# A change to a kernel

A Trainium2 kernel in raw Bass for eight cores. Each change is traced through the code before it is run; then its result is given, and at the end why.

## The inputs

From the reference program:

~~~python
kernel_name = 'mk_seq_preln_d1_jaxref_2048_2ab35a'
def setup_inputs(seed: int = 0):
    np.random.seed(seed)
    _w = jnp.asarray
    def _L0_attn_setup():
        import jax, jax.numpy as jnp
        import numpy as np
        D_MODEL = 2048
        N_QUERY = 4
        N_HEAD = 8
        D_HEAD = D_MODEL // (N_QUERY * N_HEAD)
        D_KV = D_HEAD * N_HEAD
        BATCH, SEQ = (2, 2048)
        key = jax.random.key(seed)
        ks = jax.random.split(key, 5)
        w_scale = 1.0 / np.sqrt(D_MODEL).astype(np.float32)
        x = jax.random.normal(ks[0], (BATCH, SEQ, D_MODEL), jnp.float32)
        Wq = jax.random.normal(ks[1], (D_MODEL, D_MODEL), jnp.float32) * w_scale
        Wk = jax.random.normal(ks[2], (D_KV, D_MODEL), jnp.float32) * w_scale
        Wv = jax.random.normal(ks[3], (D_KV, D_MODEL), jnp.float32) * w_scale
        memory = jax.random.normal(ks[4], (D_KV, D_KV), jnp.float32) * 0.02
        memory_norm = jnp.ones((D_KV, 1), jnp.float32)
        memory_weight = jnp.ones((1,), jnp.float32)
        return dict(x=x, Wq=Wq, Wk=Wk, Wv=Wv, memory=memory, memory_norm=memory_norm, memory_weight=memory_weight)
    _L0_attn_in = _L0_attn_setup()
    def _L0_ffn_setup():
        import jax, jax.numpy as jnp
        import numpy as np
        HIDDEN = 2048
        INTER = 8192
        B, S = (4, 1024)
        def _qmatmul(x, w_int8, scale):
            y = jnp.einsum('bsh,ho->bso', x, w_int8.astype(x.dtype))
            return y * scale
        key = jax.random.key(seed)
        ks = jax.random.split(key, 7)
        x = jax.random.normal(ks[0], (B, S, HIDDEN), dtype=jnp.float32)
        w_gate = jax.random.randint(ks[1], (HIDDEN, INTER), -128, 128, dtype=jnp.int32).astype(jnp.int8)
        w_up = jax.random.randint(ks[2], (HIDDEN, INTER), -128, 128, dtype=jnp.int32).astype(jnp.int8)
        w_down = jax.random.randint(ks[3], (INTER, HIDDEN), -128, 128, dtype=jnp.int32).astype(jnp.int8)
        s_gate = jax.random.uniform(ks[4], (INTER,), dtype=jnp.float32) * 0.02 + 0.001
        s_up = jax.random.uniform(ks[5], (INTER,), dtype=jnp.float32) * 0.02 + 0.001
        s_down = jax.random.uniform(ks[6], (HIDDEN,), dtype=jnp.float32) * 0.02 + 0.001
        return {'x': x, 'w_gate': w_gate, 'w_up': w_up, 'w_down': w_down, 's_gate': s_gate, 's_up': s_up, 's_down': s_down}
    _L0_ffn_in = _L0_ffn_setup()
    _d = {
        "L0_attn_x": _L0_attn_in["x"],
        "L0_attn_Wq": _L0_attn_in["Wq"],
        "L0_attn_Wk": _L0_attn_in["Wk"],
        "L0_attn_Wv": _L0_attn_in["Wv"],
        "L0_attn_memory": _L0_attn_in["memory"],
        "L0_attn_memory_norm": _L0_attn_in["memory_norm"],
        "L0_attn_memory_weight": _L0_attn_in["memory_weight"],
        "L0_ffn_w_gate": _L0_ffn_in["w_gate"],
        "L0_ffn_w_up": _L0_ffn_in["w_up"],
        "L0_ffn_w_down": _L0_ffn_in["w_down"],
        "L0_ffn_s_gate": _L0_ffn_in["s_gate"],
        "L0_ffn_s_up": _L0_ffn_in["s_up"],
        "L0_ffn_s_down": _L0_ffn_in["s_down"],
    }
    _x0 = _d["L0_attn_x"]
    _d["L0_attn_x"] = jax.random.normal(jax.random.fold_in(jax.random.key(seed), 1), (4, 2048, 2048), dtype=_x0.dtype)
    del _x0
    return _d
~~~

## The kernel

This version passes the check below. Parts that the changes do not touch are left out, as marked.

~~~python
import contextlib
import numpy as np
import ml_dtypes
import concourse.bass as bass
import concourse.mybir as mybir
from concourse.bass_utils import run_bass_kernel_spmd
F32 = mybir.dt.float32
BF16 = mybir.dt.bfloat16
I8 = mybir.dt.int8
I32 = mybir.dt.int32
AF = mybir.ActivationFunctionType
ALU = mybir.AluOpType
AX = mybir.AxisListType
BF = ml_dtypes.bfloat16
D = 2048
INTER = 8192
EPS = 1e-5
RD = 1.0 / 2048.0
HALF_EXP = 0x1FBD1DF5
BOUND = -1.05 / 8.0
SEM_NAMES = (
    "const", "wv", "wk", "memw", "xs0", "xs1", "xs2", "x1a", "x1b", "out",
    "ring0", "ring1", "ring2", "ring3",
    "bn", "sqrt", "apply", "tr", "trev", "kv", "kvfree", "ksq", "qsq", "vinit", "wcol", "csu",
    "fdone", "ffree", "bias", "sc", "ex", "av", "avfree", "num", "rcp", "pt", "padd", "stat",
    "emin", "eexp", "sigma", "tm", "var2", "sqrt2", "ln2", "th", "fuse", "y", "dve", "pool", "accz",
)
MEM_AT = {6: (0, 0), 9: (0, 1), 12: (0, 2), 15: (0, 3), 22: (1, 0), 25: (1, 1), 28: (1, 2), 31: (1, 3)}
ELU_AT = {p - 1: m for p, m in MEM_AT.items()}
STAT_AT = {7: (0, 0), 10: (0, 1), 13: (0, 2), 16: (0, 3), 23: (1, 0), 26: (1, 1), 29: (1, 2)}
LS_AT = 17
LN2_AT = (18, 19, 20)
V_LS = 24
V_LN = 28
def group_size(key):
    return {"q": 16, "g": 16, "u": 16, "d": 16, "md": 4, "mf": 4}.get(key[0], 1)
def pair_groups(P):
    b, i2 = divmod(P, 16)
    j = i2 + 2
    m = MEM_AT.get(P)
    md = [("md",) + m] if m else []
    mf = [("mf",) + m + (fc,) for fc in range(4)] if m else []
    if b == 0 and j < 16:
        return ([("qn", j - 1, 1)] + md + [("q", j, 0)] + mf[0:2] + [("q", j, 1)] + mf[2:4] + [("qn", j, 0)])
    if P == 14:
        return [("qn", 15, 1)]
    if P == LS_AT:
        return [("ls", 0, 0), ("ls", 0, 1)]
    return md + mf
def ffn_groups(b):
    out = []
    for qt in range(4):
        for it in range(16):
            out += [("g", b, qt, it), ("u", b, qt, it)]
        out += [("d", b, qt, dch) for dch in range(16)]
    return out
PRO_KN = [("kn", m) for m in range(10)]
POST = [("q", 0, 0), ("kn", 10), ("q", 0, 1), ("kn", 11), ("kn", 12), ("qn", 0, 0), ("q", 1, 0), ("kn", 13),
        ("kn", 14), ("kn", 15), ("q", 1, 1), ("qn", 0, 1), ("qn", 1, 0)]
PAIRS = [pair_groups(P) for P in range(32)]
FFN = [ffn_groups(0), ffn_groups(1)]
FFN_ORDER = FFN[0][:V_LS] + [("ls", 1, 0), ("ls", 1, 1)] + FFN[0][V_LS:] + FFN[1]
ORDER = PRO_KN + POST + [g for p in PAIRS for g in p] + FFN_ORDER
GI = {g: i for i, g in enumerate(ORDER)}
FV = {g: v for v, g in enumerate(FFN[0] + FFN[1])}
QI = {(j, b): 2 * j + b for j in range(16) for b in range(2)}
MI = {m: i for i, m in enumerate(MEM_AT.values())}
def steps_of(groups):
    parts = [(g, c) for g in groups for c in range(group_size(g))]
    n = len(parts)
    return [parts[k * n // 16:(k + 1) * n // 16] for k in range(16)]
FILL = [steps_of(p) for p in PAIRS]
DONE = [[g for g, c in FILL[P][k] if c == group_size(g) - 1] for P in range(32) for k in range(16)]
def av_step(kt):
    return {11: 14, 12: 15, 13: 15, 14: 16, 15: 17}.get(kt, kt + 4)
AV_AT = {}
# ... lines 77 to 79 left out
KV = []
for _i in range(16):
    KV.append(("v", _i))
    if _i % 4 == 3:
        KV += [("k", _i // 4, kc) for kc in range(4)]
KVI = {g: i for i, g in enumerate(KV)}
def unit_of(key):
    return key[1] if key[0] == "q" else 16 + FV[key]
def slot_of(unit):
    return (unit + 2) % 4
def freed_by(unit):
    return ("q", unit, 1) if unit < 16 else (FFN[0] + FFN[1])[unit - 16]
def build_nc():
    nc = bass.Bass("TRN2", target_bir_lowering=False)
    x_d = nc.dram_tensor("x", [2048, D], F32, kind="ExternalInput").ap()
    xt_d = nc.dram_tensor("xt", [16, 128, 1024], F32, kind="ExternalInput").ap()
    wqt_d = nc.dram_tensor("wqt", [16, 128, 2048], F32, kind="ExternalInput").ap()
    wkt_d = nc.dram_tensor("wkt", [4, 128, 2048], F32, kind="ExternalInput").ap()
    wvt_d = nc.dram_tensor("wvt", [128, 8192], F32, kind="ExternalInput").ap()
    mem_d = nc.dram_tensor("memi", [128, 2048], F32, kind="ExternalInput").ap()
    mnorm_d = nc.dram_tensor("mnorm", [128, 512], F32, kind="ExternalInput").ap()
    mw_d = nc.dram_tensor("mw", [128, 1], F32, kind="ExternalInput").ap()
    wf_d = nc.dram_tensor("wf8", [192, 128, 2048], I8, kind="ExternalInput").ap()
    sg_d = nc.dram_tensor("sg", [128, 64], F32, kind="ExternalInput").ap()
    su_d = nc.dram_tensor("su", [128, 64], F32, kind="ExternalInput").ap()
    sd_d = nc.dram_tensor("sd", [128, 16], F32, kind="ExternalInput").ap()
    eyeb_d = nc.dram_tensor("eyeb", [128, 128], BF16, kind="ExternalInput").ap()
    blk_d = nc.dram_tensor("blk", [128, 128], BF16, kind="ExternalInput").ap()
    ones_d = nc.dram_tensor("ones", [128, 128], F32, kind="ExternalInput").ap()
    yt_d = nc.dram_tensor("yt", [16, 128, 1024], F32, kind="ExternalOutput").ap()
    with contextlib.ExitStack() as es:
        def sbt(n, shp, dt):
            return es.enter_context(nc.sbuf_tensor(n, shp, dt))
        def pst(n):
            return es.enter_context(nc.psum_tensor(n, [128, 512], F32))
        eyeb = sbt("eyeb_s", [128, 128], BF16)
        blk = sbt("blk_s", [128, 128], BF16)
        ones = sbt("ones_s", [128, 128], F32)
        mem_s = sbt("mem_s", [128, 4, 512], BF16)
        mnorm = sbt("mnorm_s", [128, 4, 128], BF16)
        mw_s = sbt("mw_s", [128, 1], F32)
        wcol = sbt("wcol", [128, 2], F32)
        epsc = sbt("epsc", [128, 1], F32)
        sg_s = sbt("sg_s", [128, 64], F32)
        su_s = sbt("su_s", [128, 64], F32)
        sd_s = sbt("sd_s", [128, 16], F32)
# ... lines 126 to 131 left out
        stat = sbt("stat", [128, 2, 8], F32)
        k_fm = sbt("k_fm", [128, 4, 2048], BF16)
        v_tm = sbt("v_tm", [128, 16, 4, 192], BF16)
        q0 = sbt("q0", [128, 16, 512], BF16)
        q1 = sbt("q1", [128, 16, 512], BF16)
        x1a = sbt("x1a", [128, 16, 512], F32)
        x1b = sbt("x1b", [128, 16, 512], F32)
        fused = sbt("fused", [128, 16, 512], BF16)
        ring = sbt("ring", [128, 4, 2048], BF16)
        et = sbt("et", [128, 10, 512], BF16)
        sigma = sbt("sigma", [128, 4, 512], BF16)
        sqb = sbt("sqb", [128, 2, 512], BF16)
        den = sbt("den", [128, 512], F32)
        rm = sbt("rm", [128, 512], F32)
        tm = sbt("tm", [128, 2, 512], F32)
        pt = sbt("pt", [128, 512], F32)
        acc = sbt("acc", [128, 2, 512], F32)
        sbank = [pst("ps%d" % i) for i in range(4)]
        avb = [pst("pav0"), pst("pav1")]
        fbank = [pst("pf0"), pst("pf1")]
        tbank = [avb[h][:].bitcast(BF16) for h in range(2)]
        S = {k: es.enter_context(nc.semaphore("s_" + k)) for k in SEM_NAMES}
        qs = [q0, q1]
        x1s = [x1a, x1b]
# ... lines 156 to 158 left out
        wv = q1
        wk = fused[:].rearrange("p a t -> p (a t)").rearrange("p (j f) -> p j f", f=2048)
        ring_flat = ring[:].rearrange("p s f -> p (s f)").bitcast(F32)
        xstage = [ring_flat[:, 0:2048], ring_flat[:, 2048:4096],
                  q0[:].rearrange("p a t -> p (a t)").bitcast(F32)[:, 2048:4096]]
        ringw = [ring[:, s, :].rearrange("p (c m) -> p c m", m=128) for s in range(4)]
        lnst = [et[:, 4 * s:4 * s + 4, :].rearrange("p a t -> p (a t)") for s in range(2)]
        th = et[:, 8:10, :].rearrange("p a t -> p (a t)").bitcast(F32)
        ga = sqb[:, 0, :]
        avs = [fused[:, 12 + 2 * s:14 + 2 * s, :].rearrange("p a t -> p (a t)").bitcast(F32) for s in range(2)]
        sig32 = sigma[:].rearrange("p a t -> p (a t)").bitcast(F32)
        nmean = sig32[:, 0:512]
        rstd = sig32[:, 512:1024]
        v_ev = v_tm[:].rearrange("p i a (c d) -> p i a c d", d=64)
        def run_pe(t):
            def transposes(i):
                t.wait_ge(S["apply"], i + 1)
                for h in range(2):
                    if i > 0:
                        t.wait_ge(S["trev"], 2 * i - 1 + h)
                    for c in range(8):
                        cc = 8 * h + c
                        ins = t.transpose(tbank[h][:, c * 128:(c + 1) * 128],
                                          lnst[i % 2][:, cc * 128:(cc + 1) * 128], eyeb[:])
                    ins.then_inc(S["tr"], 1)
            def project_v(i):
                gi = KVI["v", i]
                if i == 0:
                    t.wait_ge(S["wv"], 16)
                t.wait_ge(S["trev"], 2 * i + 2)
                if gi >= 4:
                    t.wait_ge(S["kvfree"], gi - 3)
                for c in range(16):
                    ins = t.matmul(sbank[gi % 4][:], lnq[i // 4][:, c, (i % 4) * 128:(i % 4 + 1) * 128],
                                   wv[:, c, :], start=(c == 0), stop=(c == 15))
                ins.then_inc(S["kv"], 1)
            def project_k(qt, kc):
                gi = KVI["k", qt, kc]
                if qt == 0 and kc == 0:
                    t.wait_ge(S["wk"], 64)
                t.wait_ge(S["kvfree"], gi - 3)
                for c in range(16):
                    ins = t.matmul(sbank[gi % 4][:], wk[:, kc, c * 128:(c + 1) * 128], lnq[qt][:, c, :],
                                   start=(c == 0), stop=(c == 15))
                ins.then_inc(S["kv"], 1)
            def part(key, c):
# ... lines 205 to 208 left out
                if c == 0 and gi >= 2:
                    t.wait_ge(S["ffree"], gi - 1)
                if kind in ("q", "g", "u", "d"):
                    unit = unit_of(key)
                    if c == 0:
                        t.wait_ge(S["ring%d" % slot_of(unit)], 16 * (unit // 4 + 1))
                    w = ringw[slot_of(unit)][:, c, :]
                    if kind == "q":
                        rhs = lnq[key[2]][:, c, :]
                    elif kind in ("g", "u"):
                        if c == 0 and key[2:] == (0, 0) and kind == "g":
                            t.wait_ge(S["ln2"], 16 * (key[1] + 1))
                        rhs = qs[key[1]][:, c, :]
                    else:
                        if key[3] == 0:
                            t.wait_ge(S["fuse"], 64 * key[1] + 16 * key[2] + c + 1)
                        rhs = fused[:, c, :]
                elif kind == "kn":
                    t.wait_ge(S["ksq"], key[1] + 1)
                    w, rhs = blk[:], sigma[:, key[1] % 4, :]
                elif kind == "qn":
                    t.wait_ge(S["qsq"], QI[key[1:]] + 1)
                    w, rhs = blk[:], sqb[:, key[2], :]
                elif kind == "md":
                    if c == 0:
                        t.wait_ge(S["sigma"], 4 * MI[key[1:3]] + 4)
                    w, rhs = mnorm[:, c, :], sigma[:, c, :]
                elif kind == "mf":
                    w, rhs = mem_s[:, c, key[3] * 128:(key[3] + 1) * 128], sigma[:, c, :]
                else:
                    t.wait_ge(S["stat"], 16 * (key[1] + 1))
                    w, rhs = ones[:], acc[:, key[2], :]
                ins = t.matmul(bank, w, rhs, start=(c == 0), stop=(c == n - 1))
                if c == n - 1:
                    ins.then_inc(S["fdone"], 1)
            def group(key):
                for c in range(group_size(key)):
                    part(key, c)
            def scores(P, k):
# ... lines 248 to 258 left out
                t.matmul(sbank[2 * (n % 2) + 1][:], k_fm[64:128, kc, k * 128:(k + 1) * 128], q[64:128, P % 16, :],
                         start=True, stop=True, tile_position=(64, 0)).then_inc(S["sc"], 1)
            def attend(P, kt):
                n = 16 * P + kt
                for s in range(2):
                    t.wait_ge(S["ex"], 2 * n + s + 1)
                    if kt == 0 and P > 0:
                        t.wait_ge(S["avfree"], 2 * P - 1 + s)
                    t.matmul(avb[s][:], v_tm[:, kt, P % 4, 64 * s:64 * s + 128], et[:, (2 * n + s) % 10, :],
                             start=(kt == 0), stop=(kt == 15)).then_inc(S["av"], 1)
            t.wait_ge(S["const"], 16 * 7)
            t.wait_ge(S["memw"], 32)
            transposes(0)
            for i in range(16):
                if i < 15:
# ... lines 274 to 296 left out
        def run_dve(v):
            n_own = [0]
            def own(ins):
                n_own[0] += 1
                ins.then_inc(S["dve"], 1)
                return n_own[0]
            v.memset(epsc[:], EPS)
            v.memset(v_tm[:, :, :, 64:128], 1.0).then_inc(S["vinit"], 1)
            v.wait_ge(S["wcol"], 1)
            v.tensor_scalar(out=wcol[:, 1:2], in0=wcol[:, 0:1], scalar1=-1.0, scalar2=1.0,
                            op0=ALU.mult, op1=ALU.add).then_inc(S["csu"], 1)
            v.tensor_scalar(out=sg_s[:], in0=sg_s[:], scalar1=0.5, scalar2=None,
                            op0=ALU.mult).then_inc(S["csu"], 1)
            v.wait_ge(S["csu"], 2)
            v.tensor_tensor(su_s[:], su_s[:], sg_s[:], ALU.mult).then_inc(S["csu"], 1)
            def st(i, c):
                return stat[:, i % 2, c:c + 1]
            def moments(i):
                v.wait_ge(S["xs%d" % (i % 3)], 16 * (i // 3 + 1))
                for c in range(4):
                    ins = v.bn_stats(bst[:, i % 2, 6 * c:6 * c + 6], xstage[i % 3][:, c * 512:(c + 1) * 512])
                n = own(ins)
                v.wait_ge(S["dve"], n)
                v.bn_aggr(stat[:, i % 2, 0:2], bst[:, i % 2, :]).then_inc(S["bn"], 1)
            def normalize(i):
                v.wait_ge(S["sqrt"], i + 1)
                n = own(v.reciprocal(st(i, 3), st(i, 2)))
                v.wait_ge(S["dve"], n)
                n = own(v.scalar_tensor_tensor(out=st(i, 4), in0=st(i, 0), scalar=-1.0, in1=st(i, 3),
                                               op0=ALU.mult, op1=ALU.mult))
                if i >= 2:
                    v.wait_ge(S["tr"], 2 * i - 2)
                v.wait_ge(S["dve"], n)
                v.tensor_scalar(out=lnst[i % 2], in0=xstage[i % 3], scalar1=st(i, 3), scalar2=st(i, 4),
                                op0=ALU.mult, op1=ALU.add).then_inc(S["apply"], 1)
            def k_square(m):
                qt, kc = divmod(m, 4)
                if m >= 4:
                    v.wait_ge(S["fdone"], GI["kn", m - 4] + 1)
                v.wait_ge(S["kvfree"], KVI["k", qt, kc] + 1)
                kk = k_fm[:, kc, qt * 512:(qt + 1) * 512]
                v.tensor_tensor(sigma[:, kc, :], kk, kk, ALU.mult).then_inc(S["ksq"], 1)
            def bias_of(j, b, n):
                P = 16 * b + j
# ... lines 341 to 355 left out
            def evacuate(key):
# ... lines 357 to 371 left out
                    v.tensor_copy(qs[b][:, j, :], bank).then_inc(S["ffree"], 1)
# ... lines 373 to 392 left out
                elif kind == "ls":
# ... lines 394 to 396 left out
                    else:
                        v.tensor_scalar(out=rstd, in0=bank, scalar1=RD, scalar2=EPS,
                                        op0=ALU.mult, op1=ALU.add).then_inc(S["ffree"], 1)
                        v.wait_ge(S["ffree"], gi + 1)
                        n = own(v.tensor_tensor(rm[:], nmean, nmean, ALU.mult))
                        v.wait_ge(S["dve"], n)
                        v.tensor_tensor(rstd, rstd, rm[:], ALU.subtract).then_inc(S["var2"], 1)
                elif kind == "g":
                    v.wait_ge(S["th"], 64 * key[1] + 16 * key[2] + key[3] + 1)
                    v.scalar_tensor_tensor(out=ga, in0=th, scalar=1.0, in1=bank, op0=ALU.add,
                                           op1=ALU.mult).then_inc(S["ffree"], 1)
                elif kind == "u":
                    b, qt, it = key[1:]
                    v.wait_ge(S["ffree"], gi)
                    if (b, qt, it) == (0, 0, 12):
                        v.wait_ge(S["pt"], 64)
                    v.scalar_tensor_tensor(out=fused[:, it, :], in0=bank,
                                           scalar=su_s[:, 16 * qt + it:16 * qt + it + 1], in1=ga,
# ... lines 415 to 422 left out
            def av_out(P):
                if P > 0:
                    v.wait_ge(S["pt"], 2 * P)
                for s in range(2):
                    v.wait_ge(S["av"], 32 * P + 31 + s)
                    v.tensor_copy(avs[s], avb[s][:]).then_inc(S["avfree"], 1)
                v.wait_ge(S["avfree"], 2 * P + 2)
                v.tensor_copy(den[0:64, :], avs[0][64:128, :]).then_inc(S["num"], 1)
                v.tensor_copy(den[64:128, :], avs[1][0:64, :]).then_inc(S["num"], 1)
            def den_part(P, c):
                if c == 0:
                    v.wait_ge(S["num"], 2 * P + 2)
                v.reciprocal(den[:, c * 128:(c + 1) * 128], den[:, c * 128:(c + 1) * 128]).then_inc(S["rcp"], 1)
            def elu_min(m, i4):
                b, qg = m
                if i4 == 0:
                    prev = MI[m] - 1
                    if prev >= 0:
                        v.wait_ge(S["fdone"], GI[("mf",) + list(MI)[prev] + (3,)] + 1)
                    else:
                        v.wait_ge(S["fdone"], GI["kn", 15] + 1)
                    if b == 1 and qg == 0:
                        v.wait_ge(S["ln2"], 16)
                v.tensor_scalar(out=sigma[:, i4, :], in0=qs[b][:, 4 * qg + i4, :], scalar1=0.0, scalar2=None,
                                op0=ALU.min).then_inc(S["emin"], 1)
            def elu_max(m, i4):
                b, qg = m
                v.wait_ge(S["eexp"], 4 * MI[m] + i4 + 1)
                v.scalar_tensor_tensor(out=sigma[:, i4, :], in0=sigma[:, i4, :], scalar=-1.0,
                                       in1=qs[b][:, 4 * qg + i4, :], op0=ALU.add, op1=ALU.max
                                       ).then_inc(S["sigma"], 1)
            def ln2_scale(b):
                v.wait_ge(S["sqrt2"], b + 1)
                for c in range(4):
                    n = own(v.reciprocal(rstd[:, c * 128:(c + 1) * 128], rstd[:, c * 128:(c + 1) * 128]))
                v.wait_ge(S["dve"], n)
                n = own(v.tensor_tensor(nmean, nmean, rstd, ALU.mult))
                v.wait_ge(S["dve"], n)
            def ln2_chunk(b, c):
                if c == 0:
                    v.wait_ge(S["padd"], 16 * (b + 1))
                n = own(v.tensor_tensor(tm[:, c % 2, :], x1s[b][:, c, :], rstd, ALU.mult))
                v.wait_ge(S["dve"], n)
                v.tensor_tensor(qs[b][:, c, :], tm[:, c % 2, :], nmean, ALU.add).then_inc(S["ln2"], 1)
            v.wait_ge(S["const"], 16 * 7)
            moments(0)
            for i in range(16):
                if i < 15:
# ... lines 471 to 481 left out
                evacuate(key)
                if key in (("kn", 10), ("kn", 11)):
                    k_square(key[1] + 4)
            for P in range(32):
                elu = ELU_AT.get(P)
                for k in range(16):
                    for key in DONE[16 * P + k]:
# ... lines 489 to 495 left out
                        elu_min(elu, k - 8)
                    if elu and 10 <= k < 14:
                        elu_max(elu, k - 10)
                    if P == LS_AT and k == 15:
                        ln2_scale(0)
                    if P in LN2_AT and k >= 10:
                        c = 6 * LN2_AT.index(P) + k - 10
                        if c < 16:
                            ln2_chunk(0, c)
            for at, key in enumerate(FFN_ORDER):
                evacuate(key)
                if at == 0:
                    av_out(31)
                if 1 <= at < 5:
                    den_part(31, at - 1)
                if at == V_LN:
                    ln2_scale(1)
                if V_LN < at <= V_LN + 16:
                    ln2_chunk(1, at - V_LN - 1)
        def run_act(a):
            a.wait_ge(S["const"], 16 * 7)
            a.activation(wcol[:, 0:1], mw_s[:], AF.Sigmoid).then_inc(S["wcol"], 1)
            def root(i):
                a.wait_ge(S["bn"], i + 1)
                a.activation(stat[:, i % 2, 2:3], stat[:, i % 2, 1:2], AF.Sqrt, bias=epsc[:]).then_inc(S["sqrt"], 1)
            def tile_out(i):
                for h in range(2):
                    a.wait_ge(S["tr"], 2 * i + h + 1)
                    a.activation(lnq[i // 4][:, 8 * h:8 * h + 8, (i % 4) * 128:(i % 4 + 1) * 128],
                                 tbank[h].rearrange("p (c t) -> p c t", t=128), AF.Copy).then_inc(S["trev"], 1)
            def kv_out(key):
                gi = KVI[key]
                a.wait_ge(S["kv"], gi + 1)
                if key[0] == "v":
                    if key[1] == 0:
                        a.wait_ge(S["csu"], 1)
                    a.activation(v_ev[:, key[1], :, 0:3:2, :],
                                 sbank[gi % 4][:].rearrange("p (a c d) -> p a c d", c=2, d=64),
                                 AF.Copy, scale=wcol[:, 1:2]).then_inc(S["kvfree"], 1)
                else:
                    a.activation(k_fm[:, key[2], key[1] * 512:(key[1] + 1) * 512], sbank[gi % 4][:],
                                 AF.Copy).then_inc(S["kvfree"], 1)
            a.wait_ge(S["vinit"], 1)
            root(0)
            for i in range(16):
                if i < 15:
# ... lines 542 to 551 left out
            for P in range(32):
                b, j = divmod(P, 16)
                elu = ELU_AT.get(P)
                for k in range(16):
# ... lines 556 to 559 left out
                    for s in range(2):
                        if n >= 5:
                            a.wait_ge(S["av"], 2 * (n - 5) + s + 1)
                        a.activation(et[:, (2 * n + s) % 10, :], sbank[2 * (n % 2) + s][:], AF.Exp,
                                     bias=bias_s[:, 2 * P + s:2 * P + s + 1], scale=0.125).then_inc(S["ex"], 1)
                    if elu and 9 <= k < 13:
                        a.wait_ge(S["emin"], 4 * MI[elu] + k - 9 + 1)
                        a.activation(sigma[:, k - 9, :], sigma[:, k - 9, :], AF.Exp).then_inc(S["eexp"], 1)
                    if P == LS_AT and k == 15:
                        a.wait_ge(S["var2"], 1)
                        a.activation(rstd, rstd, AF.Sqrt).then_inc(S["sqrt2"], 1)
            a.wait_ge(S["csu"], 3)
            for key in FFN_ORDER:
                if key[0] == "g":
                    b, qt, it = key[1:]
                    a.wait_ge(S["fdone"], GI[key] + 1)
                    if GI[key] > GI["g", 0, 0, 0]:
                        a.wait_ge(S["ffree"], GI[key] - 1)
                    a.activation(th, fbank[GI[key] % 2][:], AF.Tanh,
                                 scale=sg_s[:, 16 * qt + it:16 * qt + it + 1]).then_inc(S["th"], 1)
                elif key == ("ls", 1, 1):
                    a.wait_ge(S["var2"], 2)
                    a.activation(rstd, rstd, AF.Sqrt).then_inc(S["sqrt2"], 1)
        def run_pool(g):
            n_own = [0]
            def own(ins):
                n_own[0] += 1
                ins.then_inc(S["pool"], 1)
                return n_own[0]
            def load(unit):
                s = slot_of(unit)
                if unit < 4:
                    g.wait_ge(S["apply"], 14 if s >= 2 else 16)
                else:
                    g.wait_ge(S["fdone"], GI[freed_by(unit - 4)] + 1)
                src = wqt_d[unit] if unit < 16 else wf_d[(unit - 16) % 192]
                g.dma_start(out=ring[:, s, :], in_=src, single_packet=True).then_inc(S["ring%d" % s], 16)
            def pair_sum(P):
                b, c = divmod(P, 16)
                if c == 0:
                    g.wait_ge(S["x1a" if b == 0 else "x1b"], 16)
                g.wait_ge(S["avfree"], 2 * P + 2)
                g.wait_ge(S["rcp"], 4 * P + 4)
                g.wait_ge(S["pool"], n_own[0])
                n_mem = sum(1 for p in MEM_AT if p <= P)
                n_mom = sum(1 for p in STAT_AT if p <= P)
                if n_mem:
                    g.wait_ge(S["padd"], 4 * n_mem)
                if n_mom:
                    g.wait_ge(S["stat"], 4 * n_mom)
                g.wait_ge(S["accz"], 2 if P >= 23 else 1)
                g.tensor_tensor(pt[0:64, :], avs[0][0:64, :], den[0:64, :], ALU.mult).then_inc(S["pt"], 1)
                g.wait_ge(S["pt"], 2 * P + 1)
                g.tensor_tensor(pt[64:128, :], avs[1][64:128, :], den[64:128, :], ALU.mult).then_inc(S["pt"], 1)
                g.wait_ge(S["pt"], 2 * P + 2)
                own(g.tensor_tensor(x1s[b][:, c, :], x1s[b][:, c, :], pt[:], ALU.add))
            def mem_sum(m):
                b, qg = m
                for fc in range(4):
                    at = 4 * MI[m] + fc
                    g.wait_ge(S["ffree"], GI["mf", b, qg, fc] + 1)
                    g.wait_ge(S["pool"], n_own[0])
                    c = 4 * qg + fc
                    g.tensor_tensor(x1s[b][:, c, :], x1s[b][:, c, :], tm[:, at % 2, :],
                                    ALU.add).then_inc(S["padd"], 1)
            def moments(m):
                b, qg = m
                if m == (1, 0):
                    g.wait_ge(S["fdone"], GI["ls", 0, 1] + 1)
                    g.memset(acc[:], 0.0).then_inc(S["accz"], 1)
                g.wait_ge(S["accz"], b + 1)
                g.wait_ge(S["padd"], 4 * MI[m] + 4)
                for c in range(4 * qg, 4 * qg + 4):
                    g.wait_ge(S["pool"], n_own[0])
                    if c > 0:
                        g.wait_ge(S["stat"], 16 * b + c)
                    xc = x1s[b][:, c, :]
                    own(g.tensor_tensor(pt[:], xc, xc, ALU.mult))
                    own(g.tensor_tensor(acc[:, 0, :], acc[:, 0, :], xc, ALU.add))
                    g.wait_ge(S["pool"], n_own[0])
                    g.tensor_tensor(acc[:, 1, :], acc[:, 1, :], pt[:], ALU.add).then_inc(S["stat"], 1)
            g.dma_start(out=wv[:].rearrange("p c f -> p (c f)"), in_=wvt_d[:], single_packet=True
                        ).then_inc(S["wv"], 16)
            for kc in range(4):
                g.dma_start(out=wk[:, kc, :], in_=wkt_d[kc], single_packet=True).then_inc(S["wk"], 16)
            g.dma_start(out=mem_s[:].rearrange("p c f -> p (c f)"), in_=mem_d[:]).then_inc(S["memw"], 16)
            g.dma_start(out=mnorm[:].rearrange("p c f -> p (c f)"), in_=mnorm_d[:]).then_inc(S["memw"], 16)
            g.memset(acc[:], 0.0).then_inc(S["accz"], 1)
            for unit in range(4):
                load(unit)
            for P in range(32):
                if P < 16:
                    load(P + 4)
                if P > 0:
                    pair_sum(P - 1)
                if P in MEM_AT:
                    mem_sum(MEM_AT[P])
                if P in STAT_AT:
                    moments(STAT_AT[P])
            for unit in range(20, 400):
                load(unit)
                if unit == 21:
                    pair_sum(31)
                    moments((1, 3))
        def run_sync(y):
            for dst, src in ((eyeb, eyeb_d), (blk, blk_d), (ones, ones_d), (sg_s, sg_d), (su_s, su_d),
                             (sd_s, sd_d), (mw_s, mw_d)):
                y.dma_start(out=dst[:], in_=src[:]).then_inc(S["const"], 16)
            for i in range(16):
                if i >= 3:
                    y.wait_ge(S["apply"], i - 2)
                y.dma_start(out=xstage[i % 3], in_=x_d[i * 128:(i + 1) * 128, :]).then_inc(S["xs%d" % (i % 3)], 16)
            y.wait_ge(S["kv"], 32)
            y.dma_start(out=x1a[:], in_=xt_d[:, :, 0:512].rearrange("c p t -> p c t")).then_inc(S["x1a"], 16)
            y.wait_ge(S["fdone"], GI["q", 15, 1] + 1)
            y.dma_start(out=x1b[:], in_=xt_d[:, :, 512:1024].rearrange("c p t -> p c t")).then_inc(S["x1b"], 16)
            for b in range(2):
                for dch in range(16):
                    y.wait_ge(S["ffree"], GI["d", b, 3, dch] + 1)
                    y.dma_start(out=yt_d[dch, :, b * 512:(b + 1) * 512], in_=x1s[b][:, dch, :]
                                ).then_inc(S["out"], 16)
            y.wait_ge(S["out"], 16 * 32)
# ... lines 682 to 688 left out
_NC_CACHE = []
# ... lines 690 to 699 left out
    mw = np.asarray(L0_attn_memory_weight, np.float32)
# ... lines 701 to 725 left out
    eyeb = np.eye(128, dtype=BF)
    blk = np.zeros((128, 128), BF)
    blk[0:64, 0:64] = 1
    blk[64:128, 64:128] = 1
    ones = np.ones((128, 128), np.float32)
# ... lines 731 to 754 left out
~~~

## The check

Each version is built for the chip and then run in the instruction-level simulator with its race detector on. The run must end, and the outputs must be finite and agree with the reference within bounds. A version can fail by a data race, a semaphore race, a deadlock, NaN or inf, wrong values, a read of memory that it has not written, or a refusal by the build. The simulator fills memory that was never written with NaN and refuses most reads of bytes that still belong to an earlier tile.

## Change 1, to the kernel above

~~~diff
--- before.py
+++ after.py
@@ -19,34 +19,40 @@
 HALF_EXP = 0x1FBD1DF5
 BOUND = -1.05 / 8.0
 SEM_NAMES = (
-    "const", "wv", "wk", "memw", "xs0", "xs1", "xs2", "x1a", "x1b", "out",
+    "eye", "mw", "const", "wv0", "wv1", "wv2", "wv3", "wk", "memw", "xs0", "xs1", "xs2", "x1a", "x1b", "x1c", "out",
     "ring0", "ring1", "ring2", "ring3",
     "bn", "sqrt", "apply", "tr", "trev", "kv", "kvfree", "ksq", "qsq", "vinit", "wcol", "csu",
     "fdone", "ffree", "bias", "sc", "ex", "av", "avfree", "num", "rcp", "pt", "padd", "stat",
-    "emin", "eexp", "sigma", "tm", "var2", "sqrt2", "ln2", "th", "fuse", "y", "dve", "pool", "accz",
+    "emin", "eexp", "sigma", "tm", "var2", "sqrt2", "lnm", "lns", "ln2", "ln2b", "th", "fuse", "y", "dve", "pool", "accz",
 )
 MEM_AT = {6: (0, 0), 9: (0, 1), 12: (0, 2), 15: (0, 3), 22: (1, 0), 25: (1, 1), 28: (1, 2), 31: (1, 3)}
 ELU_AT = {p - 1: m for p, m in MEM_AT.items()}
 STAT_AT = {7: (0, 0), 10: (0, 1), 13: (0, 2), 16: (0, 3), 23: (1, 0), 26: (1, 1), 29: (1, 2)}
 LS_AT = 17
-LN2_AT = (18, 19, 20)
+LN2_AT = {18: (11, range(0, 5)), 19: (10, range(5, 11)), 20: (10, range(11, 16))}
+Q1_AT = {14 + i: (2 + 2 * i, 3 + 2 * i) for i in range(7)}
+F_AT = {21 + i: i for i in range(11)}
+N_EARLY = 22
 V_LS = 24
 V_LN = 28
 def group_size(key):
     return {"q": 16, "g": 16, "u": 16, "d": 16, "md": 4, "mf": 4}.get(key[0], 1)
 def pair_groups(P):
-    b, i2 = divmod(P, 16)
-    j = i2 + 2
     m = MEM_AT.get(P)
     md = [("md",) + m] if m else []
     mf = [("mf",) + m + (fc,) for fc in range(4)] if m else []
-    if b == 0 and j < 16:
-        return ([("qn", j - 1, 1)] + md + [("q", j, 0)] + mf[0:2] + [("q", j, 1)] + mf[2:4] + [("qn", j, 0)])
-    if P == 14:
-        return [("qn", 15, 1)]
-    if P == LS_AT:
-        return [("ls", 0, 0), ("ls", 0, 1)]
-    return md + mf
+    ls = [("ls", 0, 0), ("ls", 0, 1)] if P == LS_AT else []
+    if P == 0:
+        return [("qn", 1, 1), ("q", 2, 0)]
+    if P < 14:
+        return [("qn", P + 1, 0)] + md + [("q", P + 2, 0)] + mf
+    if P in Q1_AT:
+        j, j2 = Q1_AT[P]
+        prev = ("qn", 15, 0) if P == 14 else ("qn", j - 1, 1)
+        return [prev] + md + [("q", j, 1)] + mf[0:2] + [("q", j2, 1)] + mf[2:4] + ls + [("qn", j, 1)]
+    it = F_AT[P]
+    prev = [("qn", 15, 1)] if P == 21 else []
+    return prev + md + [("g", 0, 0, it)] + mf[0:2] + [("u", 0, 0, it)] + mf[2:4]
 def ffn_groups(b):
     out = []
     for qt in range(4):
@@ -59,11 +65,13 @@
         ("kn", 14), ("kn", 15), ("q", 1, 1), ("qn", 0, 1), ("qn", 1, 0)]
 PAIRS = [pair_groups(P) for P in range(32)]
 FFN = [ffn_groups(0), ffn_groups(1)]
-FFN_ORDER = FFN[0][:V_LS] + [("ls", 1, 0), ("ls", 1, 1)] + FFN[0][V_LS:] + FFN[1]
+REST = FFN[0][N_EARLY:]
+FFN_ORDER = REST[:V_LS] + [("ls", 1, 0), ("ls", 1, 1)] + REST[V_LS:] + FFN[1]
 ORDER = PRO_KN + POST + [g for p in PAIRS for g in p] + FFN_ORDER
 GI = {g: i for i, g in enumerate(ORDER)}
 FV = {g: v for v, g in enumerate(FFN[0] + FFN[1])}
-QI = {(j, b): 2 * j + b for j in range(16) for b in range(2)}
+QI = {g[1:]: i for i, g in enumerate(g for g in ORDER if g[0] == "q")}
+GATES = [g for g in ORDER if g[0] == "g"]
 MI = {m: i for i, m in enumerate(MEM_AT.values())}
 def steps_of(groups):
     parts = [(g, c) for g in groups for c in range(group_size(g))]
@@ -83,12 +91,21 @@
     if _i % 4 == 3:
         KV += [("k", _i // 4, kc) for kc in range(4)]
 KVI = {g: i for i, g in enumerate(KV)}
-def unit_of(key):
-    return key[1] if key[0] == "q" else 16 + FV[key]
+UNIT = {}
+FREED_BY = []
+for _g in ORDER:
+    if _g[0] in ("q", "g", "u", "d"):
+        if _g[0] == "q" and _g[1] < 2 and _g[2] == 1:
+            UNIT[_g] = UNIT["q", _g[1], 0]
+            FREED_BY[UNIT[_g]] = _g
+        else:
+            UNIT[_g] = len(FREED_BY)
+            FREED_BY.append(_g)
+FIRST_OF = {UNIT[g]: g for g in reversed(list(UNIT))}
+PAIR_UNITS = [[UNIT[g] for g in p if g in UNIT] for p in PAIRS]
+N_UNITS = len(FREED_BY)
 def slot_of(unit):
     return (unit + 2) % 4
-def freed_by(unit):
-    return ("q", unit, 1) if unit < 16 else (FFN[0] + FFN[1])[unit - 16]
 def build_nc():
     nc = bass.Bass("TRN2", target_bir_lowering=False)
     x_d = nc.dram_tensor("x", [2048, D], F32, kind="ExternalInput").ap()
@@ -145,6 +162,7 @@
         rm = sbt("rm", [128, 512], F32)
         tm = sbt("tm", [128, 2, 512], F32)
         pt = sbt("pt", [128, 512], F32)
+        th = sbt("th", [128, 512], F32)
         acc = sbt("acc", [128, 2, 512], F32)
         sbank = [pst("ps%d" % i) for i in range(4)]
         avb = [pst("pav0"), pst("pav1")]
@@ -163,7 +181,6 @@
                   q0[:].rearrange("p a t -> p (a t)").bitcast(F32)[:, 2048:4096]]
         ringw = [ring[:, s, :].rearrange("p (c m) -> p c m", m=128) for s in range(4)]
         lnst = [et[:, 4 * s:4 * s + 4, :].rearrange("p a t -> p (a t)") for s in range(2)]
-        th = et[:, 8:10, :].rearrange("p a t -> p (a t)").bitcast(F32)
         ga = sqb[:, 0, :]
         avs = [fused[:, 12 + 2 * s:14 + 2 * s, :].rearrange("p a t -> p (a t)").bitcast(F32) for s in range(2)]
         sig32 = sigma[:].rearrange("p a t -> p (a t)").bitcast(F32)
@@ -183,12 +200,12 @@
                     ins.then_inc(S["tr"], 1)
             def project_v(i):
                 gi = KVI["v", i]
-                if i == 0:
-                    t.wait_ge(S["wv"], 16)
                 t.wait_ge(S["trev"], 2 * i + 2)
                 if gi >= 4:
                     t.wait_ge(S["kvfree"], gi - 3)
                 for c in range(16):
+                    if i == 0 and c % 4 == 0:
+                        t.wait_ge(S["wv%d" % (c // 4)], 16)
                     ins = t.matmul(sbank[gi % 4][:], lnq[i // 4][:, c, (i % 4) * 128:(i % 4 + 1) * 128],
                                    wv[:, c, :], start=(c == 0), stop=(c == 15))
                 ins.then_inc(S["kv"], 1)
@@ -209,7 +226,7 @@
                 if c == 0 and gi >= 2:
                     t.wait_ge(S["ffree"], gi - 1)
                 if kind in ("q", "g", "u", "d"):
-                    unit = unit_of(key)
+                    unit = UNIT[key]
                     if c == 0:
                         t.wait_ge(S["ring%d" % slot_of(unit)], 16 * (unit // 4 + 1))
                     w = ringw[slot_of(unit)][:, c, :]
@@ -217,13 +234,15 @@
                         rhs = lnq[key[2]][:, c, :]
                     elif kind in ("g", "u"):
                         if c == 0 and key[2:] == (0, 0) and kind == "g":
-                            t.wait_ge(S["ln2"], 16 * (key[1] + 1))
+                            t.wait_ge(S["ln2" if key[1] == 0 else "ln2b"], 16)
                         rhs = qs[key[1]][:, c, :]
                     else:
                         if key[3] == 0:
                             t.wait_ge(S["fuse"], 64 * key[1] + 16 * key[2] + c + 1)
                         rhs = fused[:, c, :]
                 elif kind == "kn":
+                    if key[1] == 0:
+                        t.wait_ge(S["const"], 16 * 5)
                     t.wait_ge(S["ksq"], key[1] + 1)
                     w, rhs = blk[:], sigma[:, key[1] % 4, :]
                 elif kind == "qn":
@@ -231,6 +250,7 @@
                     w, rhs = blk[:], sqb[:, key[2], :]
                 elif kind == "md":
                     if c == 0:
+                        t.wait_ge(S["memw"], 32)
                         t.wait_ge(S["sigma"], 4 * MI[key[1:3]] + 4)
                     w, rhs = mnorm[:, c, :], sigma[:, c, :]
                 elif kind == "mf":
@@ -266,8 +286,7 @@
                         t.wait_ge(S["avfree"], 2 * P - 1 + s)
                     t.matmul(avb[s][:], v_tm[:, kt, P % 4, 64 * s:64 * s + 128], et[:, (2 * n + s) % 10, :],
                              start=(kt == 0), stop=(kt == 15)).then_inc(S["av"], 1)
-            t.wait_ge(S["const"], 16 * 7)
-            t.wait_ge(S["memw"], 32)
+            t.wait_ge(S["eye"], 16)
             transposes(0)
             for i in range(16):
                 if i < 15:
@@ -305,10 +324,6 @@
             v.wait_ge(S["wcol"], 1)
             v.tensor_scalar(out=wcol[:, 1:2], in0=wcol[:, 0:1], scalar1=-1.0, scalar2=1.0,
                             op0=ALU.mult, op1=ALU.add).then_inc(S["csu"], 1)
-            v.tensor_scalar(out=sg_s[:], in0=sg_s[:], scalar1=0.5, scalar2=None,
-                            op0=ALU.mult).then_inc(S["csu"], 1)
-            v.wait_ge(S["csu"], 2)
-            v.tensor_tensor(su_s[:], su_s[:], sg_s[:], ALU.mult).then_inc(S["csu"], 1)
             def st(i, c):
                 return stat[:, i % 2, c:c + 1]
             def moments(i):
@@ -403,7 +418,7 @@
                         v.tensor_tensor(rstd, rstd, rm[:], ALU.subtract).then_inc(S["var2"], 1)
                 elif kind == "g":
                     v.wait_ge(S["th"], 64 * key[1] + 16 * key[2] + key[3] + 1)
-                    v.scalar_tensor_tensor(out=ga, in0=th, scalar=1.0, in1=bank, op0=ALU.add,
+                    v.scalar_tensor_tensor(out=ga, in0=th[:], scalar=1.0, in1=bank, op0=ALU.add,
                                            op1=ALU.mult).then_inc(S["ffree"], 1)
                 elif kind == "u":
                     b, qt, it = key[1:]
@@ -456,15 +471,19 @@
                 for c in range(4):
                     n = own(v.reciprocal(rstd[:, c * 128:(c + 1) * 128], rstd[:, c * 128:(c + 1) * 128]))
                 v.wait_ge(S["dve"], n)
-                n = own(v.tensor_tensor(nmean, nmean, rstd, ALU.mult))
-                v.wait_ge(S["dve"], n)
+                v.tensor_tensor(nmean, nmean, rstd, ALU.mult).then_inc(S["lns"], 1)
+                v.wait_ge(S["lns"], b + 1)
             def ln2_chunk(b, c):
                 if c == 0:
                     v.wait_ge(S["padd"], 16 * (b + 1))
+                if b == 0:
+                    if c >= 2:
+                        v.wait_ge(S["ln2"], c - 1)
+                    v.tensor_tensor(tm[:, c % 2, :], x1s[b][:, c, :], rstd, ALU.mult).then_inc(S["lnm"], 1)
+                    return
                 n = own(v.tensor_tensor(tm[:, c % 2, :], x1s[b][:, c, :], rstd, ALU.mult))
                 v.wait_ge(S["dve"], n)
-                v.tensor_tensor(qs[b][:, c, :], tm[:, c % 2, :], nmean, ALU.add).then_inc(S["ln2"], 1)
-            v.wait_ge(S["const"], 16 * 7)
+                v.tensor_tensor(qs[b][:, c, :], tm[:, c % 2, :], nmean, ALU.add).then_inc(S["ln2b"], 1)
             moments(0)
             for i in range(16):
                 if i < 15:
@@ -482,6 +501,12 @@
                 evacuate(key)
                 if key in (("kn", 10), ("kn", 11)):
                     k_square(key[1] + 4)
+            v.wait_ge(S["const"], 16 * 5)
+            v.tensor_scalar(out=sg_s[:], in0=sg_s[:], scalar1=0.5, scalar2=None,
+                            op0=ALU.mult).then_inc(S["csu"], 1)
+            v.wait_ge(S["csu"], 2)
+            v.tensor_tensor(su_s[:], su_s[:], sg_s[:], ALU.mult).then_inc(S["csu"], 1)
+            v.wait_ge(S["csu"], 3)
             for P in range(32):
                 elu = ELU_AT.get(P)
                 for k in range(16):
@@ -496,24 +521,24 @@
                         elu_min(elu, k - 8)
                     if elu and 10 <= k < 14:
                         elu_max(elu, k - 10)
-                    if P == LS_AT and k == 15:
+                    if P == LS_AT + 1 and k == 8:
                         ln2_scale(0)
-                    if P in LN2_AT and k >= 10:
-                        c = 6 * LN2_AT.index(P) + k - 10
-                        if c < 16:
-                            ln2_chunk(0, c)
+                    if P in LN2_AT:
+                        k0, chunks = LN2_AT[P]
+                        if k >= k0 and k - k0 < len(chunks):
+                            ln2_chunk(0, chunks[k - k0])
             for at, key in enumerate(FFN_ORDER):
                 evacuate(key)
                 if at == 0:
                     av_out(31)
-                if 1 <= at < 5:
-                    den_part(31, at - 1)
+                    for c in range(4):
+                        den_part(31, c)
                 if at == V_LN:
                     ln2_scale(1)
                 if V_LN < at <= V_LN + 16:
                     ln2_chunk(1, at - V_LN - 1)
         def run_act(a):
-            a.wait_ge(S["const"], 16 * 7)
+            a.wait_ge(S["mw"], 16)
             a.activation(wcol[:, 0:1], mw_s[:], AF.Sigmoid).then_inc(S["wcol"], 1)
             def root(i):
                 a.wait_ge(S["bn"], i + 1)
@@ -535,6 +560,16 @@
                 else:
                     a.activation(k_fm[:, key[2], key[1] * 512:(key[1] + 1) * 512], sbank[gi % 4][:],
                                  AF.Copy).then_inc(S["kvfree"], 1)
+            def gate_tanh(key):
+                qt, it = key[2:]
+                at = GATES.index(key)
+                a.wait_ge(S["fdone"], GI[key] + 1)
+                if at == 0:
+                    a.wait_ge(S["csu"], 3)
+                else:
+                    a.wait_ge(S["ffree"], GI[GATES[at - 1]] + 1)
+                a.activation(th[:], fbank[GI[key] % 2][:], AF.Tanh,
+                             scale=sg_s[:, 16 * qt + it:16 * qt + it + 1]).then_inc(S["th"], 1)
             a.wait_ge(S["vinit"], 1)
             root(0)
             for i in range(16):
@@ -565,18 +600,15 @@
                     if elu and 9 <= k < 13:
                         a.wait_ge(S["emin"], 4 * MI[elu] + k - 9 + 1)
                         a.activation(sigma[:, k - 9, :], sigma[:, k - 9, :], AF.Exp).then_inc(S["eexp"], 1)
-                    if P == LS_AT and k == 15:
+                    for key in DONE[n]:
+                        if key[0] == "g":
+                            gate_tanh(key)
+                    if P == LS_AT + 1 and k == 3:
                         a.wait_ge(S["var2"], 1)
                         a.activation(rstd, rstd, AF.Sqrt).then_inc(S["sqrt2"], 1)
-            a.wait_ge(S["csu"], 3)
             for key in FFN_ORDER:
                 if key[0] == "g":
-                    b, qt, it = key[1:]
-                    a.wait_ge(S["fdone"], GI[key] + 1)
-                    if GI[key] > GI["g", 0, 0, 0]:
-                        a.wait_ge(S["ffree"], GI[key] - 1)
-                    a.activation(th, fbank[GI[key] % 2][:], AF.Tanh,
-                                 scale=sg_s[:, 16 * qt + it:16 * qt + it + 1]).then_inc(S["th"], 1)
+                    gate_tanh(key)
                 elif key == ("ls", 1, 1):
                     a.wait_ge(S["var2"], 2)
                     a.activation(rstd, rstd, AF.Sqrt).then_inc(S["sqrt2"], 1)
@@ -591,13 +623,16 @@
                 if unit < 4:
                     g.wait_ge(S["apply"], 14 if s >= 2 else 16)
                 else:
-                    g.wait_ge(S["fdone"], GI[freed_by(unit - 4)] + 1)
-                src = wqt_d[unit] if unit < 16 else wf_d[(unit - 16) % 192]
+                    g.wait_ge(S["fdone"], GI[FREED_BY[unit - 4]] + 1)
+                key = FIRST_OF[unit]
+                src = wqt_d[key[1]] if key[0] == "q" else wf_d[FV[key] % 192]
                 g.dma_start(out=ring[:, s, :], in_=src, single_packet=True).then_inc(S["ring%d" % s], 16)
             def pair_sum(P):
                 b, c = divmod(P, 16)
                 if c == 0:
                     g.wait_ge(S["x1a" if b == 0 else "x1b"], 16)
+                if P == 24:
+                    g.wait_ge(S["x1c"], 16)
                 g.wait_ge(S["avfree"], 2 * P + 2)
                 g.wait_ge(S["rcp"], 4 * P + 4)
                 g.wait_ge(S["pool"], n_own[0])
@@ -630,16 +665,24 @@
                 g.wait_ge(S["accz"], b + 1)
                 g.wait_ge(S["padd"], 4 * MI[m] + 4)
                 for c in range(4 * qg, 4 * qg + 4):
-                    g.wait_ge(S["pool"], n_own[0])
-                    if c > 0:
-                        g.wait_ge(S["stat"], 16 * b + c)
-                    xc = x1s[b][:, c, :]
-                    own(g.tensor_tensor(pt[:], xc, xc, ALU.mult))
-                    own(g.tensor_tensor(acc[:, 0, :], acc[:, 0, :], xc, ALU.add))
-                    g.wait_ge(S["pool"], n_own[0])
-                    g.tensor_tensor(acc[:, 1, :], acc[:, 1, :], pt[:], ALU.add).then_inc(S["stat"], 1)
-            g.dma_start(out=wv[:].rearrange("p c f -> p (c f)"), in_=wvt_d[:], single_packet=True
-                        ).then_inc(S["wv"], 16)
+                    moment(b, c)
+            def moment(b, c):
+                g.wait_ge(S["pool"], n_own[0])
+                if c > 0:
+                    g.wait_ge(S["stat"], 16 * b + c)
+                xc = x1s[b][:, c, :]
+                own(g.tensor_tensor(pt[:], xc, xc, ALU.mult))
+                own(g.tensor_tensor(acc[:, 0, :], acc[:, 0, :], xc, ALU.add))
+                g.wait_ge(S["pool"], n_own[0])
+                g.tensor_tensor(acc[:, 1, :], acc[:, 1, :], pt[:], ALU.add).then_inc(S["stat"], 1)
+            def ln2_add(c):
+                g.wait_ge(S["lns"], 1)
+                g.wait_ge(S["lnm"], c + 1)
+                g.tensor_tensor(q0[:, c, :], tm[:, c % 2, :], nmean, ALU.add).then_inc(S["ln2"], 1)
+            for c in range(4):
+                g.dma_start(out=wv[:, 4 * c:4 * c + 4, :].rearrange("p c f -> p (c f)"),
+                            in_=wvt_d[:, c * 2048:(c + 1) * 2048], single_packet=True).then_inc(S["wv%d" % c], 16)
+            g.wait_ge(S["wv3"], 16)
             for kc in range(4):
                 g.dma_start(out=wk[:, kc, :], in_=wkt_d[kc], single_packet=True).then_inc(S["wk"], 16)
             g.dma_start(out=mem_s[:].rearrange("p c f -> p (c f)"), in_=mem_d[:]).then_inc(S["memw"], 16)
@@ -647,32 +690,48 @@
             g.memset(acc[:], 0.0).then_inc(S["accz"], 1)
             for unit in range(4):
                 load(unit)
+            at = 4
             for P in range(32):
-                if P < 16:
-                    load(P + 4)
+                for unit in PAIR_UNITS[P + 1] if P < 31 else (at, at + 1):
+                    if unit >= 4:
+                        load(unit)
+                        at = unit + 1
                 if P > 0:
                     pair_sum(P - 1)
                 if P in MEM_AT:
                     mem_sum(MEM_AT[P])
                 if P in STAT_AT:
                     moments(STAT_AT[P])
-            for unit in range(20, 400):
+                if P in LN2_AT:
+                    for c in LN2_AT[P][1]:
+                        ln2_add(c)
+            load(at)
+            load(at + 1)
+            pair_sum(31)
+            g.wait_ge(S["padd"], 32)
+            for c in range(4):
+                load(at + 2 + c)
+                moment(1, 12 + c)
+            for unit in range(at + 6, N_UNITS):
                 load(unit)
-                if unit == 21:
-                    pair_sum(31)
-                    moments((1, 3))
         def run_sync(y):
-            for dst, src in ((eyeb, eyeb_d), (blk, blk_d), (ones, ones_d), (sg_s, sg_d), (su_s, su_d),
-                             (sd_s, sd_d), (mw_s, mw_d)):
-                y.dma_start(out=dst[:], in_=src[:]).then_inc(S["const"], 16)
+            y.dma_start(out=mw_s[:], in_=mw_d[:]).then_inc(S["mw"], 16)
+            y.dma_start(out=eyeb[:], in_=eyeb_d[:]).then_inc(S["eye"], 16)
             for i in range(16):
+                if i == 3:
+                    for dst, src in ((blk, blk_d), (ones, ones_d), (sg_s, sg_d), (su_s, su_d), (sd_s, sd_d)):
+                        y.dma_start(out=dst[:], in_=src[:]).then_inc(S["const"], 16)
                 if i >= 3:
                     y.wait_ge(S["apply"], i - 2)
                 y.dma_start(out=xstage[i % 3], in_=x_d[i * 128:(i + 1) * 128, :]).then_inc(S["xs%d" % (i % 3)], 16)
             y.wait_ge(S["kv"], 32)
             y.dma_start(out=x1a[:], in_=xt_d[:, :, 0:512].rearrange("c p t -> p c t")).then_inc(S["x1a"], 16)
+            y.wait_ge(S["fdone"], GI["q", 15, 0] + 1)
+            y.dma_start(out=x1b[:, 0:8, :], in_=xt_d[0:8, :, 512:1024].rearrange("c p t -> p c t")
+                        ).then_inc(S["x1b"], 16)
             y.wait_ge(S["fdone"], GI["q", 15, 1] + 1)
-            y.dma_start(out=x1b[:], in_=xt_d[:, :, 512:1024].rearrange("c p t -> p c t")).then_inc(S["x1b"], 16)
+            y.dma_start(out=x1b[:, 8:16, :], in_=xt_d[8:16, :, 512:1024].rearrange("c p t -> p c t")
+                        ).then_inc(S["x1c"], 16)
             for b in range(2):
                 for dch in range(16):
                     y.wait_ge(S["ffree"], GI["d", b, 3, dch] + 1)
~~~

### Trace

1. Hunks in order.
- Semaphores: `const` splits into `eye`, `mw`, `const`; `wv` into four; `x1c`, `lnm`, `lns`, `ln2b` are new.
- Schedule: `Q1_AT`, `F_AT`, `N_EARLY` and `pair_groups` reorder the PE groups. The b=1 q groups move to P=14..20, two per pair; 11 gate/up pairs move to P=21..31.
- `QI` follows order; `GATES` is new; `UNIT`/`FREED_BY` replace `unit_of`/`freed_by`.
- SBUF: `th` gets its own 2 KiB instead of `et[:, 8:10]`.
- PE: finer wv waits, and `const`/`memw` waits moved to first use.
- DVE: the sg/su scaling moves to after POST; `ln2_chunk(0, ·)` keeps only its multiply.
- ACT: `gate_tanh` also runs inside the pairs; the Sqrt moves to P=18, k=3.
- Pool: new loads, `moment`, `ln2_add`.
- Sync: x1b is loaded in two halves.

2. Space. The printed tensors, with `th`, come to: small ones up to stat 6800, k_fm 16384, v_tm 24576, q0 and q1 32768, x1a and x1b 65536, fused 16384, ring 16384, et 10240, sigma 4096, sqb 2048, den, rm, pt and th 8192, tm 4096, acc 4096. The sum is 211600 bytes. The Trainium skill gives about 208 KiB usable. That leaves about 1,200 for lines 126 to 131, which are left out (`bst`, `bias_s` and others). `bst` holds 24 fp32 in each of 2 slots, 192 bytes; `bias_s` needs at least 64 columns, 256 bytes. The rest is not visible, so no refusal can be derived.

3. Ring units. ORDER gives q(0,0) and q(0,1) unit 0, q(1,·) unit 1, q(2..15,0) units 2..15, the b=1 q of P=14..20 units 16..29, and g/u of P=21..31 units 30..51. At P=1 Pool loads unit 4 after FREED_BY[0]=q(0,1). At P=15 it loads 20 and 21 after 16 and 17, which belong to P=14. At P=31 it loads 52 and 53, then 54 and 55 before `pair_sum(31)`. Unit 55 waits for unit 51, u(0,0,10), inside P=31. No cycle shows there, and each slot takes units four apart, so `16 * (unit // 4 + 1)` still counts right.

4. Start-up waits. `t.wait_ge(S["eye"], 16)` covers the transposes, `mw` covers the sigmoid, and each wv quarter is awaited before c = 0, 4, 8, 12. The first `blk` read is kn 0, after `const` 80. Five DMAs of 16 make 80, so that wait means all five. sg/su are scaled after `const`, and ACT's first tanh waits for `csu` 3. These hold.

5. x1b halves. The first half waits for q(15,0), the last b=0 q; the second for q(15,1). Whether lnq[0] is the first half of x1b is in lines 156 to 158, left out. Pair sums 16..23 touch chunks 0..7, and P=24 waits for `x1c`.

6. LN2 for batch 0. DVE multiplies into tm slot c%2 once `ln2` reaches c-1, that is after Pool has read chunk c-2. Pool waits for `lnm` c+1 and writes `q0[:, c, :]`. Scores of batch 0 end at P=15, before pair_sum(17) passes. `elu_min` for (1,0) waits for `ln2` 16 before overwriting sigma, where nmean lies. Ordered.

7. Early FFN. u(0,0,it) for it ≤ 10 writes fused chunks 0..10; `avs` takes 12..15, and it=12 still waits for `pt` 64. `ga` is `sqb[:, 0, :]`, last read by qn(15,0) at P=14; qn(15,1) at P=21 reads slot 1. This is clean.

8. The new b=1 order and `sqb`. PE reads `sqb[:, key[2], :]`, so every b=1 square lies in slot 1. Formerly a pair held q(j,0) and q(j,1), in two slots, and qn(j-1,1) came before q(j,1). Now `[prev] + md + [("q", j, 1)] + mf[0:2] + [("q", j2, 1)] + mf[2:4] + ls + [("qn", j, 1)]` puts two b=1 squares in a pair, with the read of the first after q(j2,1). Can the square of q(j2,1) be held back until qn(j,1) has read slot 1?

9. The guard itself is in `evacuate`, lines left out. What must hold can still be derived. In POST, q(1,1) precedes qn(0,1), and both squares use slot 1. Since that order passes, something must keep the q(1,1) square behind the qn(0,1) matmul. There it costs nothing: qn(0,1) directly follows q(1,1), and its bank wait `ffree` ≥ gi-1 covers only groups before q(1,1).

10. P=14 has no mf: qn(15,0), q(2,1), q(3,1), qn(2,1). Call q(3,1) group G. qn(2,1) is G+1 and waits for `ffree` G, all groups before q(3,1). DVE can then wait for qn(2,1) inside the evacuation of q(3,1). It proceeds.

11. P=15, MEM_AT (0,3), j=4, j2=5: qn(3,1), md, q(4,1), mf0, mf1, q(5,1), mf2, mf3, qn(4,1). Let q(5,1) be G. Then mf2 is G+1, mf3 G+2, qn(4,1) G+3.
- PE on mf2 waits for `ffree` G, met.
- PE on mf3 waits for `ffree` G+1, met once q(5,1) is copied out.
- PE on qn(4,1) waits for `ffree` G+2, which needs mf2 evacuated.
- DVE takes keys in DONE order: q(5,1), then mf2. If the square of q(5,1) is part of its evacuation, it must wait for `fdone` of qn(4,1).

DVE therefore waits for qn(4,1), while PE's qn(4,1) waits for DVE's evacuation of mf2, which lies behind that wait. Neither can move. If the wait precedes the copy, PE already stops at mf3.

12. Could the square be made elsewhere, after mf2? Pool's code is printed and has no write to sqb. ACT's pair loop hides four lines, 556 to 559, just before the exps. DVE's own hidden pair lines 489 to 495 are also few. The printed copy `v.tensor_copy(qs[b][:, j, :], bank)` stands in `evacuate`, followed by hidden lines, the natural place for the square. A deferred square would escape, but no printed line shows one. A guard absent for these groups would leave an unordered write and read of slot 1.

13. The same shape returns at P=17: q(8,1), q(9,1), ls0, ls1, qn(8,1). There qn(8,1) needs ls0 evacuated, behind the held square of q(9,1). So reordering one pair's mf would not be the only exposure.

14. Gate tanh in pairs. `gate_tanh` waits for `fdone`, then for the previous gate's `ffree`. DVE's gate evacuation waits for `th` at FV order, 64b+16qt+it+1, which matches GATES order. No other cycle is found.

15. Weighing. Step 11 rests on a guard that POST proves must exist in some form and on DVE's in-order queue; its exact line is unseen. It is reached on every schedule, at P=15, before the new LN2 and FFN work. The alternative is a race on sqb slot 1, should the guard cover only POST. The forecast is a run that stops with PE and DVE waiting on each other in pair 15.

Verdict before the run: it deadlocks (chance of passing: 17 in 100).

### Result

The version deadlocked.

~~~text
DeadlockException: Deadlock detected!
simulate(): machine quiescent with 5 timeline(s) still parked — deadlock:
  Core 0: PE waits for DVE, DVE waits for PE.
  Core 0: PE is stuck at I-3344 (EventSemaphore, just before kernel.py:261): s_ffree (Sem133) is 76 and must be >= 77. DVE I-13596 (TensorScalarPtr, kernel.py:406) would add 1, but comes 5 instructions after I-13591, where DVE is stuck; 431 more instructions would add to it.
  Core 0: DVE is stuck at I-13591 (EventSemaphore, just before kernel.py:391): s_fdone (Sem132) is 78 and must be >= 79. PE I-3346 (Matmult, kernel.py:261) would add 1, but comes 2 instructions after I-3344, where PE is stuck; 429 more instructions would add to it.
  Core 0: SP is stuck at I-18799 (EventSemaphore, just before kernel.py:733): s_fdone (Sem132) is 78 and must be >= 100. PE I-3346 (Matmult, kernel.py:261) would add 1, but comes 2 instructions after I-3344, where PE is stuck; 429 more instructions would add to it.
  Core 0: ACT is stuck at I-17042 (EventSemaphore, just before kernel.py:598): s_sc (Sem135) is 256 and must be >= 257. PE I-3358 (Matmult, kernel.py:279) would add 1, but comes 14 instructions after I-3344, where PE is stuck; 255 more instructions would add to it.
  Core 0: PL is stuck at I-19196 (EventSemaphore, just before kernel.py:658): s_ffree (Sem133) is 76 and must be >= 77. DVE I-13596 (TensorScalarPtr, kernel.py:406) would add 1, but comes 5 instructions after I-13591, where DVE is stuck; 431 more instructions would add to it.
~~~

## Trying a fix

Step 11 found it: PE stops before qn(4,1), group 78, needing s_ffree 77 from mf2, group 76; DVE, inside q(5,1), needs s_fdone 79 from group 78. A repair must place qn(j,1) directly after q(j2,1), which also mends pair 17 of step 13.

~~~diff
--- before.py
+++ after.py
@@ -50,5 +50,5 @@
         j, j2 = Q1_AT[P]
         prev = ("qn", 15, 0) if P == 14 else ("qn", j - 1, 1)
-        return [prev] + md + [("q", j, 1)] + mf[0:2] + [("q", j2, 1)] + mf[2:4] + ls + [("qn", j, 1)]
+        return [prev] + md + [("q", j, 1)] + mf[0:2] + [("q", j2, 1), ("qn", j, 1)] + mf[2:4] + ls
     it = F_AT[P]
     prev = [("qn", 15, 1)] if P == 21 else []
~~~

With q(j2,1) as G and qn(j,1) as G+1, the bank wait is ffree G, which excludes G's own evacuation. All counts follow ORDER, and no space is added. In pair 17 the two groups fall in steps 14 and 15, so DVE waits across a step; PE needs only ACT there. The main risk is a hidden fault in the later early-gate or batch 1 norm work, whose evacuation lines are partly unseen. Chance of passing: 70 in 100.

The patched version passed the check.

The pass confirms that the cycle is gone in pair 15 and that the rest of change 1 passes with it; the patched version was not run on a chip. The patch cures the fault and gives up no part of the change. "must place" is too strong: putting `("qn", j, 1)` before q(j2,1), or after mf2 alone, also meets the bank wait. "PE needs only ACT there" was a guess at left-out lines.

## Why change 1 failed

The rule comes from the printed bank wait, `t.wait_ge(S["ffree"], gi - 1)`, and the message: a matmul that frees a scratch slot may not need an evacuation that stands in DVE's queue behind the wait for that matmul. In the starting kernel a pair held one b=1 square, and qn(j-1,1) opened the pair ahead of q(j,1), so the matmul that freed the slot came before the group whose evacuation waited for it. A chip would hang too (not run): VectorE is strict FIFO, and the Trainium skill lists unsatisfiable semaphore waits as a hang cause.

The trace in hindsight. The forecast was right, and by the real cause; step 11 decided it. Steps 9, 11 and 12 rested on the guard and the place of the square in the left-out lines of `evacuate`. The result settles both: the guard covers these groups, and the wait comes after the copy, since the copy of q(5,1) was already counted in `ffree`. The race on slot 1 that step 15 kept open did not occur. The shape named in step 13 for pair 17 was never reached; the patched version does not have it, since qn(8,1) there precedes the ls groups.

To carry over. When groups in a shared PE order are rearranged over two alternating banks, check that the matmul which frees a scratch slot needs no evacuation that stands behind the wait for that matmul; directly after the group whose evacuation waits for it is a safe place. Each group put between them can add a bank wait that the held engine must meet.
